# A change to a kernel

A Trainium2 kernel in raw Bass. Each change is traced through the code before it is run; then its result is given, and at the end why.

## The inputs

From the reference program:

~~~python
kernel_name = 'mk_flamingo_gated_d2_seqx_r8_715ac1'
~~~

The reference program's inputs, by name, type and shape:

~~~text
x: float32 [8, 128, 256]
ctx_2048: float32 [8, 128, 256]
g_xattn: float32 [2]
g_ffn: float32 [2]
L0_xattn_Wq: float32 [256, 256]
L0_xattn_bq: float32 [256]
L0_xattn_Wk: float32 [256, 256]
L0_xattn_bk: float32 [256]
L0_xattn_Wv: float32 [256, 256]
L0_xattn_bv: float32 [256]
L0_xattn_Wo: float32 [256, 256]
L0_xattn_bo: float32 [256]
L0_ffn_router_w: float32 [256, 8]
L0_ffn_gate_w: float32 [8, 256, 512]
L0_ffn_up_w: float32 [8, 256, 512]
L0_ffn_down_w: float32 [8, 512, 256]
L1_xattn_q_w: float32 [256, 256]
L1_xattn_q_b: float32 [256]
L1_xattn_k_w: float32 [256, 256]
L1_xattn_k_b: float32 [256]
L1_xattn_v_w: float32 [256, 256]
L1_xattn_v_b: float32 [256]
L1_xattn_k_img_w: float32 [256, 256]
L1_xattn_k_img_b: float32 [256]
L1_xattn_v_img_w: float32 [256, 256]
L1_xattn_v_img_b: float32 [256]
L1_xattn_o_w: float32 [256, 256]
L1_xattn_o_b: float32 [256]
L1_xattn_norm_q_w: float32 [256]
L1_xattn_norm_k_w: float32 [256]
L1_xattn_norm_k_img_w: float32 [256]
L1_ffn_ln1_w: float32 [256]
L1_ffn_ln2_w: float32 [256]
L1_ffn_wq: float32 [256, 2048]
L1_ffn_wk: float32 [256, 2048]
L1_ffn_wv: float32 [256, 2048]
L1_ffn_wo: float32 [2048, 256]
L1_ffn_gate_w: float32 [16, 256]
L1_ffn_eg_w: float32 [16, 176, 256]
L1_ffn_eu_w: float32 [16, 176, 256]
L1_ffn_ed_w: float32 [16, 256, 176]
L1_ffn_sg_w: float32 [352, 256]
L1_ffn_su_w: float32 [352, 256]
L1_ffn_sd_w: float32 [256, 352]
~~~

## The kernel

This version passes the check below. Parts that the changes do not touch are left out, as marked.

~~~python
from contextlib import ExitStack
import concourse.bass as bass
from concourse import mybir
F32 = mybir.dt.float32
F32R = mybir.dt.float32r
BF16 = mybir.dt.bfloat16
ALU = mybir.AluOpType
ACT = mybir.ActivationFunctionType
AX = mybir.AxisListType
B, S, D = 8, 128, 256
P = 128
T = B * S
C = D // P
XH, XD = 16, 16
AH, AD = 16, 128
E0, I0 = 8, 512
E1, I1, SI = 16, 176, 352
TOPK = 6
HALF = T // 2
# ... lines 20 to 26 stand in the diff
    def __init__(self, eng, sem):
        self.eng, self.sem, self.base, self.n = eng, sem, 0, 0
    def link(self, ins):
        self.n += 1
        ins.then_inc(self.sem, 1)
        self.eng.wait_ge(self.sem, self.base + self.n)
    def leave(self, start, steps, count):
        assert self.n == steps, (self.n, steps)
        self.base, self.n = start + count * steps, 0
def after(eng, sem, n):
    if isinstance(n, int) and n <= 0:
        return
    eng.wait_ge(sem, n)
def build(nc, ctx_d, x_d, wx_d, vec_d, gate_d, rw0_d, rw1_d, moe0_d, moe1_d, attn_d, out_d):
    stack = ExitStack()
    with stack:
        def sb(name, shape, dt=F32, where=None):
            return (where or stack).enter_context(nc.sbuf_tensor(name, shape, dt))
        def sem(name):
            return stack.enter_context(nc.semaphore(name))
        PS = stack.enter_context(nc.psum_tensor("PS", [P, 8, 512], F32))
        X = sb("X", [P, B, D])
        WX = [sb(f"WX{i}", [P, C, 4 * D]) for i in range(2)]
        head_rows = sb("head_rows", [P, HT])
        vecs = sb("vecs", [P, len(VEC), D])
        gates = sb("gates", [P, 4])
        tg = sb("tg", [P, 4])
        ident = sb("ident", [P, P])
        identb = sb("identb", [P, P], BF16)
# ... lines 56 to 65 stand in the diff
        rstd = sb("rstd", [P, B])
        mhalf = sb("mhalf", [P, B])
# ... lines 68 to 73 stand in the diff
        cT = [sb(f"cT{i}", [P, C, S], where=a) for i in range(2)]
        kvs = sb("kvs", [P, 2 * D], where=a)
# ... lines 76 to 81 left out
        probT = sb("probT", [P, XH, S], where=a)
        mx = sb("mx", [P, XH], where=a)
        rden = sb("rden", [P, XH], where=a)
        cx = sb("cx", [P, XH, XD], where=a)
# ... lines 86 to 94 stand in the diff
        wh = [sb(f"wh{i}", [P, 3 * D], F32R, f) for i in range(2)]
        wl = [sb(f"wl{i}", [P, 3 * D], F32R, f) for i in range(2)]
# ... lines 97 to 101 left out
        lg = sb("lg", [P, B, E1], where=f)
        pr = sb("pr", [P, B, E1], where=f)
        wk = sb("wk", [P, B, E1], where=f)
        cw = sb("cw", [P, B, E1 + 2], where=f)
        cr = sb("cr", [P, B, E1 + 2], where=f)
        top8 = sb("top8", [P, B, 8], where=f)
        red = sb("red", [P, B], where=f)
        cw3 = sb("cw3", [P, B, 3, 32], BF16, f)
        fxn = [sb(f"fxn{i}", [P, D], where=f) for i in range(2)]
# ... lines 111 to 126 left out
        rsum = sb("rsum", [P, B], where=g)
        causal = sb("causal", [P, S], where=g)
# ... lines 129 to 134 stand in the diff
        pool_turns, stats_done, rstd_done = sem("pool_turns"), sem("stats_done"), sem("rstd_done")
        dve_chain, pool_chain = sem("dve_chain"), sem("pool_chain")
        phase_end = sem("phase_end")
        class Xs:
            def __init__(s, n):
# ... lines 140 to 148 left out
                s.normed = sem(f"x{n}_normed")
# ... lines 150 to 154 left out
        class Fs:
            def __init__(s, n):
# ... lines 157 to 159 left out
                s.tlo = sem(f"f{n}_tlo")
                s.lg_done = sem(f"f{n}_lg_done")
                s.lg_out = sem(f"f{n}_lg_out")
                s.ex_done = sem(f"f{n}_ex_done")
# ... lines 164 to 166 left out
                s.w_in = sem(f"f{n}_w_in")
                s.w_in1 = sem(f"f{n}_w_in1")
                s.w_split = sem(f"f{n}_w_split")
                s.g_done = sem(f"f{n}_g_done")
                s.u_done = sem(f"f{n}_u_done")
                s.c_done = sem(f"f{n}_c_done")
                s.d_done = sem(f"f{n}_d_done")
                s.silu_done = sem(f"f{n}_silu_done")
# ... lines 175 to 178 left out
                s.acc_done = sem(f"f{n}_acc_done")
                s.y_out = sem(f"f{n}_y_out")
                s.yt_done = sem(f"f{n}_yt_done")
# ... lines 182 to 188 stand in the diff
            sem(k) for k in ("aw_split", "ring_done", "ring_act", "ring_dve", "ahi_done"))
        masked, aexp_done, norm_done, wo_done = (sem(k) for k in ("masked", "aexp_done", "norm_done", "wo_done"))
        ay_out, ayt_done, ay_free = (sem(k) for k in ("ay_out", "ayt_done", "ay_free"))
        block = stack.enter_context(nc.Block())
        def pool_wait(pool, sm_, n):
            after(pool, sm_, n)
            if not isinstance(n, int):
                pool.sem_inc(pool_turns, 1)
        def barrier(eng, k):
            eng.drain().then_inc(phase_end, 1)
            eng.wait_ge(phase_end, 5 * k)
# ... lines 200 to 217 left out
        def xattn_pe(pe, L):
# ... lines 219 to 239 left out
            def scores(par, j):
# ... lines 241 to 373 left out
        def ln_stats(dve, ch, src, use):
            for b in range(B):
                i = nc.vector.bn_stats(st[:, b, :], src[:, b, :])
            ch.link(i)
            for b in range(B):
                i = nc.vector.bn_aggr(mv[:, b, :], st[:, b, :])
            ch.link(i)
            nc.vector.tensor_scalar(ms[:, :].unsqueeze(2), mv[:, :, 1:2], LN_EPS, None, ALU.add).then_inc(stats_done, 1)
            dve.wait_ge(rstd_done, use)
        def ln_scale(out, src, b):
            return nc.vector.tensor_scalar(out, src, mv[:, b, 0:1], rstd[:, b:b + 1], ALU.subtract, ALU.mult)
        def power(pool, use):
            pool.wait_ge(stats_done, use)
            nc.gpsimd.tensor_tensor(rstd[:, :], ms[:, :], mhalf[:, :], ALU.pow).then_inc(rstd_done, 1)
# ... lines 388 to 460 left out
        def xattn_pool(pool, L):
            s = xs[L]
            def norm(b, part, src, ready):
                base = 6 * b + 3 * part
# ... lines 465 to 469 left out
                nc.gpsimd.tensor_tensor(src, src, vec(("nk1", "nq1")[part]), ALU.mult).then_inc(s.normed, 1)
                pool.sem_inc(s.pool_steps, 1)
# ... lines 472 to 490 left out
        def xattn_sp(sp, L):
# ... lines 492 to 505 stand in the diff
                after(pe, lo_done, b - 1)
                for c in range(C):
                    m = nc.tensor.transpose(PS[:, b % 2, c * P:(c + 1) * P], src[b % 2][:, c * P:(c + 1) * P], ident[:, :])
                m.then_inc(done, 1)
        def columns_act(act, done, hi_done):
            for b in range(B):
                act.wait_ge(done, b + 1)
                nc.scalar.activation(tT[:, :, b * S:(b + 1) * S], PS[:, b % 2, 0:D].rearrange("p (c s) -> p c s", c=C), ACT.Copy)
                nc.scalar.activation(tTh[:, :, b * S:(b + 1) * S], PS[:, b % 2, 0:D].rearrange("p (c s) -> p c s", c=C), ACT.Copy).then_inc(hi_done, 1)
        def columns_lo(dve, b, hi_done, lo_done):
            dve.wait_ge(hi_done, b + 1)
            split_lo(tTl[:, :, b * S:(b + 1) * S], PS[:, b % 2, 0:D].rearrange("p (c s) -> p c s", c=C), tTh[:, :, b * S:(b + 1) * S]).then_inc(lo_done, 1)
        def route_pe(pe, L):
# ... lines 519 to 522 left out
            for b in range(B):
                pe.wait_ge(s.tlo, b + 1)
                for c in range(C):
                    m = nc.tensor.matmul(PS[:, 2, b * E1:b * E1 + n], tT[:, c, b * S:(b + 1) * S], rw[:, c, lo_:hi_], start=(c == 0), stop=(c == C - 1))
            m.then_inc(s.lg_done, 1)
# ... lines 528 to 532 left out
        def route_act(act, L):
            s = fs[L]
            n = (E0, E1)[L]
            act.wait_ge(s.lg_out, 1)
            nc.scalar.activation(pr[:, :, 0:n], lg[:, :, 0:n], ACT.Exp, scale=(-1.0, 1.0)[L]).then_inc(s.ex_done, 1)
            act.wait_ge(s.ct_done, 1)
            nc.scalar.activation(cwT[:, :], PS[0:rows, 3, :].bitcast(BF16), ACT.Copy).then_inc(s.cwt_ready, 1)
        def route_dve(dve, L, ch):
# ... lines 541 to 544 left out
            def wide(x):
                return x.unsqueeze(2).broadcast_to([P, B, n])
# ... lines 547 to 581 stand in the diff
                if part == 2:
                    last.then_inc(s.cw_done, 1)
                    break
                ch.link(last)
                ch.link(v.tensor_tensor(cr[:, :, 0:full], src, cw3[:, :, part, 0:full], ALU.subtract))
                src = cr[:, :, 0:full]
        def loop_tiles(eng, J, body):
            body(0, 0, 0)
            body(1, 1, 0)
            pairs = (J - 2) // 2
# ... lines 592 to 602 left out
        def experts_pe(pe, L, J):
# ... lines 604 to 606 left out
            def down(u, half, par):
                pe.wait_ge(s.lo_done, u + 1)
                for c in range(C):
                    w0 = 2 * D + c * P
                    m = three(pe, acc(half, c), wh[par][:, w0:w0 + P], wl[par][:, w0:w0 + P], hhh[half][:, :], hhl[half][:, :], False, False, skip_group_check=True)
                m.then_inc(s.d_done, 1)
            def tile(j, par, cnt):
                pe.wait_ge(s.w_split, 3 * j + 3)
                for half in range(2):
                    u = 2 * j + half
                    t0 = half * HALF
                    for mat, bank, done, free in ((0, 0, s.g_done, s.silu_done), (1, 1, s.u_done, s.a_done)):
                        after(pe, free, u)
                        for c in range(C):
                            w0 = mat * D + c * P
# ... lines 622 to 633 left out
        def experts_act(act, L, J):
            s = fs[L]
            def tile(j, par, cnt):
                for half in range(2):
                    u = 2 * j + half
                    act.wait_ge(s.g_done, u + 1)
                    after(act, s.a_done, u - 1)
                    nc.scalar.activation(act_s[half][:, :], PS[:, 0, :], ACT.Silu).then_inc(s.silu_done, 1)
                    act.wait_ge(s.h_done, u + 1)
                    after(act, s.d_done, u - 1)
                    nc.scalar.activation(hhh[half][:, :], hh[half][:, :], ACT.Copy).then_inc(s.hi_done, 1)
            loop_tiles(act, J, tile)
        def experts_dve(dve, L, J):
            s = fs[L]
            def tile(j, par, cnt):
                for half in range(2):
                    u = 2 * j + half
                    dve.wait_ge(s.u_done, u + 1)
                    dve.wait_ge(s.silu_done, u + 1)
                    nc.vector.tensor_tensor(act_s[half][:, :], act_s[half][:, :], PS[:, 1, :], ALU.mult).then_inc(s.a_done, 1)
                    dve.wait_ge(s.a_done, u + 1)
                    dve.wait_ge(s.c_done, u + 1)
                    nc.vector.tensor_tensor(hh[half][:, :], act_s[half][:, :], PS[:, 2, :], ALU.mult).then_inc(s.h_done, 1)
                    dve.wait_ge(s.hi_done, u + 1)
                    split_lo(hhl[half][:, :], hh[half][:, :], hhh[half][:, :]).then_inc(s.lo_done, 1)
            loop_tiles(dve, J, tile)
        def experts_pool(pool, L, J, start=0):
            s = fs[L]
            def tile(j, par, cnt):
                pool_wait(pool, (s.w_in, s.w_in1)[par], 16 * cnt + 16)
                if not (isinstance(j, int) and j == 0):
                    pool_wait(pool, s.d_done, 2 * j - 2)
                nc.gpsimd.tensor_copy(wh[par][:, :], wraw[par][:, :]).then_inc(s.w_split, 1)
                nc.gpsimd.tensor_copy(selj[par][:, :], sel[:, bass.ds(j * P, P)]).then_inc(s.w_split, 1)
                pool_wait(pool, s.w_split, 3 * j + 2)
                nc.gpsimd.tensor_tensor(wl[par][:, :], wraw[par][:, :], wh[par][:, :].bitcast(F32), ALU.subtract).then_inc(s.w_split, 1)
            loop_tiles(pool, J, tile)
        def experts_sp(sp, L, J, w_d):
            s = fs[L]
            def tile(j, par, cnt):
                after(sp, s.w_split, 3 * j - 3)
                sp.dma_start(wraw[par][:, :], w_d[bass.ds(j, 1), :, :].rearrange("a p n -> (a p) n")).then_inc((s.w_in, s.w_in1)[par], 16)
            loop_tiles(sp, J, tile)
        def rows_pe(pe, acc_ready, done, free):
            pe.wait_ge(acc_ready, 4)
            for b in range(B):
                after(pe, free, b - 1)
                for c in range(C):
                    m = nc.tensor.transpose(PS[:, b % 2, c * P:(c + 1) * P], yT[:, c, b * S:(b + 1) * S], ident[:, :])
                m.then_inc(done, 1)
        def acc_act(act, acc_done, out):
            for half in range(2):
# ... lines 686 to 691 stand in the diff
                w, bank = which * D, PS[:, si % 4, :]
                for c in range(C):
                    m = three(pe, bank, ah[par][:, w + c * P:w + (c + 1) * P], al[par][:, w + c * P:w + (c + 1) * P],
                              tTh[:, c, half * HALF:(half + 1) * HALF], tTl[:, c, half * HALF:(half + 1) * HALF], c == 0, c == C - 1)
# ... lines 696 to 703 left out
            def pairs(lhs, rhs, half, si):
# ... lines 705 to 713 left out
            def wo(h, par):
                pe.wait_ge(aw_split, 4 * h + 4)
                for half in range(2):
                    for c in range(C):
                        w0 = 2 * D + c * P
# ... lines 719 to 813 left out
        def attn_dve(dve, ch):
# ... lines 815 to 822 left out
            def mask(h, half, r, si, d):
                dve.wait_ge(ring_done, r + 1)
                part = sm[:, 4 * half:4 * half + 4, :]
# ... lines 826 to 831 left out
            def norm(h, half):
                dve.wait_ge(aexp_done, 8 * h + 4 * half + 4)
                part = sm[:, 4 * half:4 * half + 4, :]
# ... lines 835 to 837 left out
            def head(h, par, last=False):
                r, si, n = PRE_RING + h * PER_RING, PRE_RING, 1 - par
                d = PRE_RD + PER_R * h
                step, vt = (1, 4) if last else (2, 10)
# ... lines 842 to 860 left out
        def attn_pool(pool):
            def split(h, par, dst, src, n, k):
                nc.gpsimd.tensor_copy(ah[par][:, dst:dst + n], araw[par][:, src:src + n]).then_inc(aw_split, 1)
                pool_wait(pool, aw_split, 4 * h + k + 1)
                nc.gpsimd.tensor_tensor(al[par][:, dst:dst + n], araw[par][:, src:src + n], ah[par][:, dst:dst + n].bitcast(F32), ALU.subtract).then_inc(aw_split, 1)
# ... lines 866 to 878 left out
        def attn_sp(sp):
            def load(par, src):
                sp.dma_start(araw[par][:, :], src).then_inc(aw_in[par], 16)
            load(0, attn_d[0])
            load(1, attn_d[1])
            with sp.Fori(1, AH // 2) as i:
                for par in range(2):
                    h = 2 * i + par
# ... lines 887 to 894 stand in the diff
            for L in range(2):
                sp.dma_start(WX[L][:, :, :], wx_d[L]).then_inc(wx_in, 16)
            sp.dma_start(vecs[:, :, :].rearrange("p a d -> p (a d)"), vec_d.partition_broadcast(P)).then_inc(vec_in, 16)
            sp.dma_start(gates[:, :], gate_d.partition_broadcast(P)).then_inc(vec_in, 16)
            sp.dma_start(rw[:, :, 0:E0], rw0_d).then_inc(vec_in, 16)
# ... lines 900 to 906 stand in the diff
            attn_sp(sp)
            barrier(sp, 4)
            experts_sp(sp, 1, J1, moe1_d)
            for b in range(B):
                sp.wait_ge(fs[1].tile_out, b + 1)
                sp.dma_start(out_d[b], X[:, b, :]).then_inc(out_done, 16)
            sp.wait_ge(out_done, 16 * B)
        @block.gpsimd
        def _(pool):
# ... lines 916 to 923 stand in the diff
            gp.affine_select(out=head_rows[:, :], in_=head_rows[:, :], compare_op=ALU.is_ge, fill=0.0, base=0,
                             pattern=[[-XD, HT]], channel_multiplier=1).then_inc(const_done, 1)
            pool.wait_ge(const_done, 3)
# ... lines 927 to 959 stand in the diff
            nc.scalar.activation(tg[:, :], gates[:, :], ACT.Tanh).then_inc(tg_done, 1)
# ... lines 961 to 970 stand in the diff
            columns_act(act, t_done, thi_done)
            attn_act(act)
            for half in range(2):
                for c in range(C):
                    act.wait_ge(wo_done, AH + 1)
                    nc.scalar.activation(ayT[:, c, half * HALF:(half + 1) * HALF], acc(half, c), ACT.Copy).then_inc(ay_out, 1)
            barrier(act, 4)
# ... lines 978 to 980 left out
            acc_act(act, fs[1].acc_done, fs[1].y_out)
        @block.tensor
        def _(pe):
# ... lines 984 to 993 stand in the diff
            columns_pe(pe, gxn, n_done, t_done, tlo_done)
            attn_pe(pe)
# ... lines 996 to 1001 left out
            barrier(pe, 4)
# ... lines 1003 to 1005 left out
            rows_pe(pe, fs[1].y_out, fs[1].yt_done, fs[1].y_free)
        @block.vector
        def _(dve):
# ... lines 1009 to 1015 stand in the diff
                ch.link(v.memset(rank8[:, e:e + 1], float(E0 - e)))
# ... lines 1017 to 1020 left out
            barrier(dve, 1)
            def normed(b, s_n, s_hi, s_lo, make):
                make(b)
                if b:
# ... lines 1025 to 1041 stand in the diff
            xattn_dve(dve, 1, ch)
            barrier(dve, 3)
            ln_stats(dve, ch, X, 4)
            for b in range(B):
                ch.link(ln_scale(Z[:, b, :], X[:, b, :], b))
            def row_scales(use, tmp):
                for b in range(B):
                    scale = mean_square(Z[:, b, :], tmp[:, :], ms[:, b:b + 1])
                    if b < B - 1:
                        ch.link(scale)
                scale.then_inc(stats_done, 1)
                dve.wait_ge(rstd_done, use)
            def scaled(out, b, weight):
                return v.scalar_tensor_tensor(out=out[b % 2][:, :], in0=Z[:, b, :], scalar=rstd[:, b:b + 1], in1=vec(weight), op0=ALU.mult, op1=ALU.mult)
            row_scales(5, gjunk)
            for b in range(B):
                after(dve, t_done, b - 1)
                normed(b, n_done, thi_done, tlo_done, lambda b: scaled(gxn, b, "ln1").then_inc(n_done, 1))
            dve.wait_ge(const_done, 6)
            attn_dve(dve, ch)
            for b in range(B):
                dve.wait_ge(ayt_done, b + 1)
                v.tensor_tensor(Z[:, b, :], PS[:, b % 2, 0:D], Z[:, b, :], ALU.add).then_inc(ay_free, 1)
            dve.wait_ge(ay_free, B)
            barrier(dve, 4)
            s = fs[1]
            row_scales(6, fjunk)
            for b in range(B):
                after(dve, s.t_done, b - 1)
                normed(b, s.n_done, s.thi, s.tlo, lambda b: scaled(fxn, b, "ln2").then_inc(s.n_done, 1))
            route_dve(dve, 1, ch)
            experts_dve(dve, 1, J1)
            for b in range(B):
                dve.wait_ge(s.yt_done, b + 1)
                v.tensor_tensor(Z[:, b, :], PS[:, b % 2, 0:D], Z[:, b, :], ALU.add).then_inc(s.y_free, 1)
                dve.wait_ge(s.y_free, b + 1)
                v.scalar_tensor_tensor(out=X[:, b, :], in0=Z[:, b, :], scalar=tg[:, 3:4], in1=X[:, b, :], op0=ALU.mult, op1=ALU.add).then_inc(s.tile_out, 1)
def kernel(**inputs):
# ... lines 1080 to 1083 left out
    def columns(m):
        return m.reshape(C, P, -1).transpose(1, 0, 2)
    def cross(k, v, q, o):
        return columns(np.concatenate([m.T for m in (k, v, q, o)], axis=1))
    def expert_tiles(gate, up, down, J):
        pad = ((0, J * P - gate.shape[0]), (0, 0))
# ... lines 1090 to 1097 stand in the diff
        "x": a["x"],
        "wx": np.stack([cross(*(a["L0_xattn_" + k] for k in ("Wk", "Wv", "Wq", "Wo"))),
                        cross(*(a["L1_xattn_" + k] for k in ("k_img_w", "v_img_w", "q_w", "o_w")))]),
        "vec": np.concatenate([a[k] for k in (
            "L0_xattn_bk", "L0_xattn_bv", "L0_xattn_bq", "L0_xattn_bo", "L1_xattn_k_img_b", "L1_xattn_v_img_b",
            "L1_xattn_q_b", "L1_xattn_o_b", "L1_xattn_norm_k_img_w", "L1_xattn_norm_q_w", "L1_ffn_ln1_w", "L1_ffn_ln2_w")]),
# ... lines 1104 to 1110 stand in the diff
        "attn": np.concatenate(heads + [a["L1_ffn_wo"].reshape(AH, P, D)], axis=2),
    }
    arrays = {k: np.ascontiguousarray(v) for k, v in arrays.items()}
# ... lines 1114 to 1118 left out
~~~

## The check

Each version is built for the chip and then run in the instruction-level simulator with its race detector on. The run must end, and the outputs must be finite and agree with the reference within bounds. A version can fail by a data race, a semaphore race, a deadlock, NaN or inf, wrong values, a read of memory that it has not written, or a refusal by the build. The simulator fills memory that was never written with NaN and refuses most reads of bytes that still belong to an earlier tile.

## Change 1, to the kernel above

~~~diff
--- before.py
+++ after.py
@@ -20,7 +20,8 @@
 NEG = -3.0e38
 LN_EPS, RMS_EPS = 1e-5, 1e-6
 HT = P // XD
-J0 = E0 * I0 // P
+SLOTS = T // P + E0 - 1
+EW = 2 * C * I0 + I0 // P * D
 J1 = -(-(E1 * I1 + SI) // P)
 VEC = ["bk0", "bv0", "bq0", "bo0", "bk1", "bv1", "bq1", "bo1", "nk1", "nq1", "ln1", "ln2"]
 class Chain:
@@ -56,10 +57,12 @@
         zeros = sb("zeros", [P, 512], F32R)
         rank8 = sb("rank8", [P, E0])
         rw = sb("rw", [P, C, E0 + E1])
-        tT = sb("tT", [P, C, T])
-        tTh = sb("tTh", [P, C, T], F32R)
-        tTl = sb("tTl", [P, C, T], F32R)
-        Z = sb("Z", [P, B, D])
+        sel = sb("sel", [3 * 32, J1 * P], BF16)
+        expert_ids = sb("expert_ids", [P, E0])
+        upto = sb("upto", [P, E0, E0])
+        earlier = sb("earlier", [P, P])
+        ones = sb("ones", [P, P])
+        tile_ids = sb("tile_ids", [P, SLOTS])
         st = sb("st", [P, B, 6])
         mv = sb("mv", [P, B, 2])
         ms = sb("ms", [P, B])
@@ -68,6 +71,8 @@
         kms = sb("kms", [P, 4])
         def vec(name):
             return vecs[:, VEC.index(name), :]
+        w0 = ExitStack()
+        WE = sb("WE", [P, E0, EW], where=w0)
         a = ExitStack()
         xn = sb("xn", [P, D], where=a)
         xT = sb("xT", [P, C, S], where=a)
@@ -86,9 +91,40 @@
         cxT = sb("cxT", [P, C, S], where=a)
         otmp = sb("otmp", [P, D], where=a)
         a.close()
+        e = ExitStack()
+        FX = sb("FX", [P, B, D], where=e)
+        rT = sb("rT", [P, C, T], where=e)
+        xs_s = [sb(f"xs_s{i}", [P, D], where=e) for i in range(2)]
+        xsT = [sb(f"xsT{i}", [P, C, P], where=e) for i in range(2)]
+        gs = [sb(f"gs{i}", [P, I0], where=e) for i in range(2)]
+        hs = sb("hs", [P, I0], where=e)
+        hT = sb("hT", [P, I0 // P, P], where=e)
+        y_s = [sb(f"y_s{i}", [P, D], where=e) for i in range(2)]
+        YG = sb("YG", [P, B, D], where=e)
+        route = sb("route", [P, B, E0], where=e)
+        rexp = sb("rexp", [P, B, E0], where=e)
+        hot = sb("hot", [P, B + 1, E0], where=e)
+        rmax = sb("rmax", [P, B], where=e)
+        rfirst = sb("rfirst", [P, B], where=e)
+        place = sb("place", [P, B + 1, E0], where=e)
+        more_than = sb("more_than", [P, E0, E0], where=e)
+        tiles_of = sb("tiles_of", [P, E0], where=e)
+        ends = sb("ends", [P, E0], where=e)
+        starts = sb("starts", [P, E0], where=e)
+        below = sb("below", [P, SLOTS, E0], where=e)
+        posf = sb("posf", [P, B], where=e)
+        pos = sb("pos", [P, B], mybir.dt.uint32, e)
+        exf = sb("exf", [P, SLOTS], where=e)
+        ex = sb("ex", [P, SLOTS], mybir.dt.int32, e)
+        e.close()
+        w0.close()
+        l1 = ExitStack()
+        tT = sb("tT", [P, C, T], where=l1)
+        tTh = sb("tTh", [P, C, T], F32R, l1)
+        tTl = sb("tTl", [P, C, T], F32R, l1)
+        Z = sb("Z", [P, B, D], where=l1)
         f = ExitStack()
         rows = 3 * 32
-        sel = sb("sel", [rows, J0 * P], BF16, f)
         selj = [sb(f"selj{i}", [rows, P], BF16, f) for i in range(2)]
         cwT = sb("cwT", [rows, T], BF16, f)
         wraw = [sb(f"wraw{i}", [P, 3 * D], where=f) for i in range(2)]
@@ -129,6 +165,9 @@
         gxn = [sb(f"gxn{i}", [P, D], where=g) for i in range(2)]
         gjunk = sb("gjunk", [P, D], where=g)
         g.close()
+        l1.close()
+        xs_d = nc.dram_tensor("xs_d", (SLOTS * P, D), F32).ap()
+        ys_d = nc.dram_tensor("ys_d", (SLOTS * P, D), F32).ap()
         x_in, vec_in, out_done = sem("x_in"), sem("vec_in"), sem("out_done")
         wx_in = sem("wx_in")
         const_done, tg_done = sem("const_done"), sem("tg_done")
@@ -182,7 +221,16 @@
                 s.y_free = sem(f"f{n}_y_free")
                 s.tile_out = sem(f"f{n}_tile_out")
         xs = [Xs(0), Xs(1)]
-        fs = [Fs(0), Fs(1)]
+        fs = [None, Fs(1)]
+        class Es:
+            n_done, t_done, t_free, lg_done, ex_done, hot_done, place_done, pos_done = (
+                sem("e_" + k) for k in ("n_done", "t_done", "t_free", "lg_done", "ex_done", "hot_done", "place_done", "pos_done"))
+            w_in, zero_in, scattered, gathered = (sem("e_" + k) for k in ("w_in", "zero_in", "scattered", "gathered"))
+            xs_in = [sem("e_xs_in0"), sem("e_xs_in1")]
+            y_out = [sem("e_y_out0"), sem("e_y_out1")]
+            xt_done, xt_ready, g_done, u_done, silu_done = (sem("e_" + k) for k in ("xt_done", "xt_ready", "g_done", "u_done", "silu_done"))
+            h_ready, ht_done, ht_ready, d_done, y_ready = (sem("e_" + k) for k in ("h_ready", "ht_done", "ht_ready", "d_done", "y_ready"))
+            lg_out, zeroed = sem("e_lg_out"), sem("e_zeroed")
         n_done, t_done, thi_done, tlo_done = (sem("n_" + k) for k in ("n_done", "t_done", "thi_done", "tlo_done"))
         aw_in = [sem("aw_in0"), sem("aw_in1")]
         aw_split, ring_done, ring_act, ring_dve, ahi_done = (
@@ -492,14 +540,24 @@
             s = xs[L]
             def load(par, src):
                 sp.dma_start(cT[par][:, :, :], src).then_inc(s.ctx_in[par], 16)
+            def expert_weights(e):
+                if L == 0:
+                    sp.dma_start(WE[:, e, :], moe0_d[e]).then_inc(Es.w_in, 16)
             load(0, ctx_d[0])
             load(1, ctx_d[1])
+            expert_weights(0)
+            expert_weights(1)
             for b, small_uses in ((2, 2), (3, 6), (4, 10)):
                 sp.wait_ge(s.small_done, small_uses)
                 load(b % 2, ctx_d[b])
+                expert_weights(b)
             for n in range(B - 5):
                 sp.wait_ge(s.small_done, PRE_SMALL + PER_SMALL * n + 4)
                 load((n + 5) % 2, ctx_d[n + 5])
+                expert_weights(n + 5)
+            if L == 0:
+                sp.wait_ge(Es.zeroed, 1)
+                sp.dma_start(xs_d.rearrange("(j p) n -> p j n", p=P), zeros[:, 0:D].bitcast(F32).unsqueeze(1).broadcast_to([P, SLOTS, D])).then_inc(Es.zero_in, 16)
         def columns_pe(pe, src, ready, done, lo_done):
             for b in range(B):
                 pe.wait_ge(ready, b + 1)
@@ -547,35 +605,23 @@
             dve.wait_ge(s.lg_done, 1)
             scores = PS[:, 2, 0:B * E1].rearrange("p (b e) -> p b e", e=E1)[:, :, 0:n]
             ch.link(v.memset(cw3[:, :, :, :], 0.0))
-            if L == 0:
-                v.tensor_copy(lg[:, :, 0:n], scores).then_inc(s.lg_out, 1)
-                dve.wait_ge(s.ex_done, 1)
-                ch.link(v.tensor_scalar(wk[:, :, 0:n], pr[:, :, 0:n], 1.0, None, ALU.add))
-                ch.link(v.reciprocal(pr[:, :, 0:n], wk[:, :, 0:n]))
-                ch.link(v.tensor_reduce(red[:, :], pr[:, :, 0:n], AX.X, ALU.max))
-                ch.link(v.tensor_tensor(wk[:, :, 0:n], pr[:, :, 0:n], wide(red[:, :]), ALU.is_equal))
-                ch.link(v.tensor_tensor(wk[:, :, 0:n], wk[:, :, 0:n], rank8[:, :].unsqueeze(1).broadcast_to([P, B, n]), ALU.mult))
-                ch.link(v.tensor_reduce(red[:, :], wk[:, :, 0:n], AX.X, ALU.max))
-                ch.link(v.tensor_tensor(wk[:, :, 0:n], wk[:, :, 0:n], wide(red[:, :]), ALU.is_equal))
-                ch.link(v.tensor_tensor(cw[:, :, 0:n], wk[:, :, 0:n], pr[:, :, 0:n], ALU.mult))
-            else:
-                ch.link(v.tensor_reduce(red[:, :], scores, AX.X, ALU.max))
-                v.tensor_tensor(lg[:, :, :], scores, wide(red[:, :]), ALU.subtract).then_inc(s.lg_out, 1)
-                dve.wait_ge(s.ex_done, 1)
-                ch.link(v.tensor_reduce(red[:, :], pr[:, :, :], AX.X, ALU.add))
-                ch.link(v.reciprocal(red[:, :], red[:, :]))
-                ch.link(v.tensor_tensor(pr[:, :, :], pr[:, :, :], wide(red[:, :]), ALU.mult))
-                for b in range(B):
-                    ch.link(v.max(top8[:, b, :], pr[:, b, :]))
-                ch.link(v.memset(top8[:, :, TOPK:8], -1.0))
-                for b in range(B):
-                    ch.link(v.match_replace(wk[:, b, :], top8[:, b, :], pr[:, b, :], -2.0))
-                ch.link(v.tensor_tensor(wk[:, :, :], wk[:, :, :], pr[:, :, :], ALU.not_equal))
-                ch.link(v.tensor_tensor(wk[:, :, :], wk[:, :, :], pr[:, :, :], ALU.mult))
-                ch.link(v.tensor_reduce(red[:, :], wk[:, :, :], AX.X, ALU.add))
-                ch.link(v.reciprocal(red[:, :], red[:, :]))
-                ch.link(v.memset(cw[:, :, E1:E1 + 2], 1.0))
-                ch.link(v.tensor_tensor(cw[:, :, 0:E1], wk[:, :, :], wide(red[:, :]), ALU.mult))
+            ch.link(v.tensor_reduce(red[:, :], scores, AX.X, ALU.max))
+            v.tensor_tensor(lg[:, :, :], scores, wide(red[:, :]), ALU.subtract).then_inc(s.lg_out, 1)
+            dve.wait_ge(s.ex_done, 1)
+            ch.link(v.tensor_reduce(red[:, :], pr[:, :, :], AX.X, ALU.add))
+            ch.link(v.reciprocal(red[:, :], red[:, :]))
+            ch.link(v.tensor_tensor(pr[:, :, :], pr[:, :, :], wide(red[:, :]), ALU.mult))
+            for b in range(B):
+                ch.link(v.max(top8[:, b, :], pr[:, b, :]))
+            ch.link(v.memset(top8[:, :, TOPK:8], -1.0))
+            for b in range(B):
+                ch.link(v.match_replace(wk[:, b, :], top8[:, b, :], pr[:, b, :], -2.0))
+            ch.link(v.tensor_tensor(wk[:, :, :], wk[:, :, :], pr[:, :, :], ALU.not_equal))
+            ch.link(v.tensor_tensor(wk[:, :, :], wk[:, :, :], pr[:, :, :], ALU.mult))
+            ch.link(v.tensor_reduce(red[:, :], wk[:, :, :], AX.X, ALU.add))
+            ch.link(v.reciprocal(red[:, :], red[:, :]))
+            ch.link(v.memset(cw[:, :, E1:E1 + 2], 1.0))
+            ch.link(v.tensor_tensor(cw[:, :, 0:E1], wk[:, :, :], wide(red[:, :]), ALU.mult))
             src = cw[:, :, 0:full]
             for part in range(3):
                 last = v.tensor_copy(cw3[:, :, part, 0:full], src)
@@ -686,6 +732,185 @@
                 for c in range(C):
                     act.wait_ge(acc_done, 1)
                     nc.scalar.activation(yT[:, c, half * HALF:(half + 1) * HALF], acc(half, c), ACT.Copy).then_inc(out, 1)
+        def slots(eng, body):
+            for j in range(3):
+                body(j, j % 2, (j - 3) // 2 if j % 2 else (j - 4) // 2)
+            pairs = (SLOTS - 5) // 2
+            with eng.Fori(0, pairs) as i:
+                body(2 * i + 3, 1, i)
+                body(2 * i + 4, 0, i)
+            for j in (SLOTS - 2, SLOTS - 1):
+                body(j, j % 2, pairs)
+        def is_last(j):
+            return isinstance(j, int) and j == SLOTS - 1
+        def is_first(j):
+            return isinstance(j, int) and j == 0
+        def tile_rows(d, j):
+            return d.rearrange("(j p) n -> j p n", p=P)[bass.ds(j, 1), :, :].rearrange("a p n -> (a p) n")
+        def ffn_pe(pe):
+            s = Es
+            for b in range(B):
+                pe.wait_ge(s.n_done, b + 1)
+                after(pe, s.t_free, b - 1)
+                for c in range(C):
+                    m = nc.tensor.transpose(PS[:, b % 2, c * P:(c + 1) * P], FX[:, b, c * P:(c + 1) * P], ident[:, :])
+                m.then_inc(s.t_done, 1)
+            for b in range(B):
+                pe.wait_ge(s.t_free, b + 1)
+                for c in range(C):
+                    m = nc.tensor.matmul(PS[:, 2, b * E0:(b + 1) * E0], rT[:, c, b * S:(b + 1) * S], rw[:, c, 0:E0], start=(c == 0), stop=(c == C - 1))
+            m.then_inc(s.lg_done, 1)
+            pe.wait_ge(s.hot_done, 1)
+            pl = PS[:, 3, 0:(B + 1) * E0].rearrange("p (b e) -> p b e", e=E0)
+            nc.tensor.matmul(pl, earlier[:, :], hot[:, :, :], start=True, stop=False, skip_group_check=True)
+            for b in range(B):
+                m = nc.tensor.matmul(pl[:, b + 1:B + 1, :], ones[:, :], hot[:, b, :].unsqueeze(1).broadcast_to([P, B - b, E0]),
+                                     start=False, stop=(b == B - 1), skip_group_check=True)
+            m.then_inc(s.place_done, 1)
+            def columns(par, loads):
+                pe.wait_ge(s.xs_in[par], 16 * loads)
+                for c in range(C):
+                    m = nc.tensor.transpose(PS[:, 5, c * P:(c + 1) * P], xs_s[par][:, c * P:(c + 1) * P], ident[:, :])
+                m.then_inc(s.xt_done, 1)
+            def up(e, par, mat, done):
+                w = WE[:, bass.ds(e, 1), mat * C * I0:(mat + 1) * C * I0].rearrange("p a (c n) -> p (a c) n", c=C)
+                for c in range(C):
+                    m = nc.tensor.matmul(PS[:, 2 * mat + par, :], xsT[par][:, c, :], w[:, c, :], start=(c == 0), stop=(c == C - 1))
+                m.then_inc(done, 1)
+            def turn_hidden(j):
+                pe.wait_ge(s.h_ready, j + 1)
+                for k in range(I0 // P):
+                    m = nc.tensor.transpose(PS[:, 4, k * P:(k + 1) * P], hs[:, k * P:(k + 1) * P], ident[:, :])
+                m.then_inc(s.ht_done, 1)
+            def down(j, par):
+                e = pe.value_load(ex[0:1, bass.ds(j, 1)], min_val=0, max_val=E0 - 1)
+                pe.wait_ge(s.ht_ready, j + 1)
+                w = WE[:, bass.ds(e, 1), 2 * C * I0:EW].rearrange("p a (k n) -> p (a k) n", n=D)
+                for k in range(I0 // P):
+                    m = nc.tensor.matmul(PS[:, 6 + par, 0:D], hT[:, k, :], w[:, k, :], start=(k == 0), stop=(k == I0 // P - 1))
+                m.then_inc(s.d_done, 1)
+            def tile(j, par, i):
+                e = pe.value_load(ex[0:1, bass.ds(j, 1)], min_val=0, max_val=E0 - 1)
+                pe.wait_ge(s.xt_ready, j + 1)
+                up(e, par, 0, s.g_done)
+                if not is_first(j):
+                    turn_hidden(j - 1)
+                if not is_last(j):
+                    columns(1 - par, i + 3)
+                up(e, par, 1, s.u_done)
+                if not is_first(j):
+                    down(j - 1, 1 - par)
+            pe.wait_ge(s.pos_done, 1)
+            pe.wait_ge(s.w_in, 16 * E0)
+            columns(0, 1)
+            slots(pe, tile)
+            turn_hidden(SLOTS - 1)
+            down(SLOTS - 1, (SLOTS - 1) % 2)
+        def ffn_act(act):
+            s = Es
+            for b in range(B):
+                act.wait_ge(s.t_done, b + 1)
+                nc.scalar.activation(rT[:, :, b * S:(b + 1) * S], PS[:, b % 2, 0:D].rearrange("p (c s) -> p c s", c=C), ACT.Copy).then_inc(s.t_free, 1)
+            act.wait_ge(s.lg_out, 1)
+            nc.scalar.activation(rexp[:, :, :], route[:, :, :], ACT.Exp, scale=-1.0).then_inc(s.ex_done, 1)
+            def columns(j, par):
+                act.wait_ge(s.xt_done, j + 1)
+                nc.scalar.activation(xsT[par][:, :, :].rearrange("p c s -> p (c s)"), PS[:, 5, 0:D], ACT.Copy).then_inc(s.xt_ready, 1)
+            def hidden_columns(j):
+                act.wait_ge(s.ht_done, j + 1)
+                nc.scalar.activation(hT[:, :, :].rearrange("p k s -> p (k s)"), PS[:, 4, :], ACT.Copy).then_inc(s.ht_ready, 1)
+            def tile(j, par, i):
+                act.wait_ge(s.g_done, j + 1)
+                nc.scalar.activation(gs[par][:, :], PS[:, par, :], ACT.Silu).then_inc(s.silu_done, 1)
+                if not is_first(j):
+                    hidden_columns(j - 1)
+                if not is_last(j):
+                    columns(j + 1, 1 - par)
+            columns(0, 0)
+            slots(act, tile)
+            hidden_columns(SLOTS - 1)
+        def ffn_dve(dve, ch):
+            s, v = Es, nc.vector
+            ln_stats(dve, ch, X, 2)
+            for b in range(B):
+                ln_scale(FX[:, b, :], X[:, b, :], b).then_inc(s.n_done, 1)
+            ch.link(v.memset(hot[:, B, :], 0.0))
+            dve.wait_ge(s.lg_done, 1)
+            v.tensor_copy(route[:, :, :].rearrange("p b e -> p (b e)"), PS[:, 2, 0:B * E0]).then_inc(s.lg_out, 1)
+            dve.wait_ge(s.ex_done, 1)
+            ch.link(v.tensor_scalar(rexp[:, :, :], rexp[:, :, :], 1.0, None, ALU.add))
+            ch.link(v.reciprocal(route[:, :, :], rexp[:, :, :]))
+            ch.link(v.tensor_reduce(rmax[:, :], route[:, :, :], AX.X, ALU.max))
+            ch.link(v.tensor_tensor(rexp[:, :, :], route[:, :, :], rmax[:, :].unsqueeze(2).broadcast_to([P, B, E0]), ALU.is_equal))
+            ch.link(v.tensor_tensor(rexp[:, :, :], rexp[:, :, :], rank8[:, :].unsqueeze(1).broadcast_to([P, B, E0]), ALU.mult))
+            ch.link(v.tensor_reduce(rfirst[:, :], rexp[:, :, :], AX.X, ALU.max))
+            v.tensor_tensor(hot[:, 0:B, :], rexp[:, :, :], rfirst[:, :].unsqueeze(2).broadcast_to([P, B, E0]), ALU.is_equal).then_inc(s.hot_done, 1)
+            ch.link(v.tensor_scalar(rmax[:, :], rmax[:, :], tg[:, 2:3], None, ALU.mult))
+            dve.wait_ge(s.place_done, 1)
+            ch.link(v.tensor_copy(place[:, :, :].rearrange("p b e -> p (b e)"), PS[:, 3, 0:(B + 1) * E0]))
+            ch.link(v.tensor_scalar(starts[:, :], place[:, B, :], 1.0 / P, None, ALU.mult))
+            ch.link(v.tensor_tensor(more_than[:, :, :], starts[:, :].unsqueeze(2).broadcast_to([P, E0, B]),
+                                    expert_ids[:, :].unsqueeze(1).broadcast_to([P, E0, B]), ALU.is_gt))
+            ch.link(v.tensor_reduce(tiles_of[:, :], more_than[:, :, :], AX.X, ALU.add))
+            ch.link(v.tensor_tensor(more_than[:, :, :], upto[:, :, :], tiles_of[:, :].unsqueeze(1).broadcast_to([P, E0, E0]), ALU.mult))
+            ch.link(v.tensor_reduce(ends[:, :], more_than[:, :, :], AX.X, ALU.add))
+            ch.link(v.tensor_tensor(starts[:, :], ends[:, :], tiles_of[:, :], ALU.subtract))
+            ch.link(v.tensor_scalar(starts[:, :], starts[:, :], float(P), None, ALU.mult))
+            ch.link(v.tensor_tensor(place[:, 0:B, :], place[:, 0:B, :], starts[:, :].unsqueeze(1).broadcast_to([P, B, E0]), ALU.add))
+            ch.link(v.tensor_tensor(place[:, 0:B, :], place[:, 0:B, :], hot[:, 0:B, :], ALU.mult))
+            ch.link(v.tensor_reduce(posf[:, :], place[:, 0:B, :], AX.X, ALU.add))
+            ch.link(v.tensor_copy(pos[:, :], posf[:, :]))
+            ch.link(v.tensor_tensor(below[:, :, :], ends[:, :].unsqueeze(1).broadcast_to([P, SLOTS, E0]),
+                                    tile_ids[:, :].unsqueeze(2).broadcast_to([P, SLOTS, E0]), ALU.is_le))
+            ch.link(v.tensor_reduce(exf[:, :], below[:, :, :], AX.X, ALU.add))
+            ch.link(v.tensor_scalar(exf[:, :], exf[:, :], float(E0 - 1), None, ALU.min))
+            v.tensor_copy(ex[:, :], exf[:, :]).then_inc(s.pos_done, 1)
+            def output_rows(j, par, stores):
+                dve.wait_ge(s.d_done, j + 1)
+                after(dve, s.y_out[par], 16 * stores)
+                v.tensor_copy(y_s[par][:, :], PS[:, 6 + par, 0:D]).then_inc(s.y_ready, 1)
+            def tile(j, par, i):
+                dve.wait_ge(s.u_done, j + 1)
+                dve.wait_ge(s.silu_done, j + 1)
+                v.tensor_tensor(hs[:, :], gs[par][:, :], PS[:, 2 + par, :], ALU.mult).then_inc(s.h_ready, 1)
+                if not is_first(j):
+                    output_rows(j - 1, 1 - par, i + 1)
+            slots(dve, tile)
+            output_rows(SLOTS - 1, (SLOTS - 1) % 2, (SLOTS - 1) // 2)
+            dve.wait_ge(s.gathered, 16 * B)
+            for b in range(B):
+                i = v.scalar_tensor_tensor(out=X[:, b, :], in0=YG[:, b, :], scalar=rmax[:, b:b + 1], in1=X[:, b, :], op0=ALU.mult, op1=ALU.add)
+            ch.link(i)
+        def ffn_pool(pool):
+            s = Es
+            power(pool, 2)
+            pool.wait_ge(s.n_done, B)
+            pool.wait_ge(s.zero_in, 16)
+            pool.wait_ge(s.pos_done, 1)
+            for b in range(B):
+                nc.gpsimd.indirect_dma_start(xs_d, bass.IndirectOffsetOnAxis(pos[:, b:b + 1], 0), FX[:, b, :], None).then_inc(s.scattered, 16)
+            for par in range(2):
+                pool.wait_ge(s.y_out[par], 16 * ((SLOTS + 1 - par) // 2))
+            for b in range(B):
+                nc.gpsimd.indirect_dma_start(YG[:, b, :], None, ys_d, bass.IndirectOffsetOnAxis(pos[:, b:b + 1], 0)).then_inc(s.gathered, 16)
+        def ffn_sp(sp):
+            s = Es
+            def load(j, par):
+                sp.dma_start(xs_s[par][:, :], tile_rows(xs_d, j)).then_inc(s.xs_in[par], 16)
+            def store(j, par):
+                sp.wait_ge(s.y_ready, j + 1)
+                sp.dma_start(tile_rows(ys_d, j), y_s[par][:, :]).then_inc(s.y_out[par], 16)
+            def tile(j, par, i):
+                if not (isinstance(j, int) and j + 2 >= SLOTS):
+                    sp.wait_ge(s.xt_done, j + 1)
+                    load(j + 2, par)
+                if not is_first(j):
+                    store(j - 1, 1 - par)
+            sp.wait_ge(s.scattered, 16 * B)
+            load(0, 0)
+            load(1, 1)
+            slots(sp, tile)
+            store(SLOTS - 1, (SLOTS - 1) % 2)
         PRE_RING, PER_RING, PRE_RA, PRE_RD, PER_R = 6, 12, 4, 2, 6
         def attn_pe(pe):
             def proj(h, par, which, half, si):
@@ -887,8 +1112,6 @@
                     sp.wait_ge(aw_split, 4 * h - 4)
                     sp.wait_ge(ring_done, PRE_RING + (h - 2) * PER_RING)
                     load(par, attn_d[bass.ds(h, 1), :, :].rearrange("a p n -> (a p) n"))
-        Js = (J0, J1)
-        Is = (I0, I1)
         @block.sync
         def _(sp):
             sp.dma_start(X[:, :, :], x_d.rearrange("b s d -> s b d")).then_inc(x_in, 16)
@@ -900,7 +1123,7 @@
             sp.dma_start(rw[:, :, E0:E0 + E1], rw1_d).then_inc(vec_in, 16)
             xattn_sp(sp, 0)
             barrier(sp, 1)
-            experts_sp(sp, 0, J0, moe0_d)
+            ffn_sp(sp)
             barrier(sp, 2)
             xattn_sp(sp, 1)
             barrier(sp, 3)
@@ -916,8 +1139,11 @@
             gp = nc.gpsimd
             gp.memset(ident[:, :], 0.0).then_inc(pool_chain, 1)
             gp.memset(identb[:, :], 0.0).then_inc(pool_chain, 1)
-            gp.memset(head_rows[:, :], 1.0).then_inc(pool_chain, 1)
-            pool.wait_ge(pool_chain, 3)
+            for m in (head_rows, earlier, ones):
+                gp.memset(m[:, :], 1.0).then_inc(pool_chain, 1)
+            pool.wait_ge(pool_chain, 5)
+            gp.affine_select(out=earlier[:, :], in_=earlier[:, :], compare_op=ALU.is_ge, fill=0.0, base=-1,
+                             pattern=[[1, P]], channel_multiplier=-1).then_inc(pool_chain, 1)
             for m in (ident, identb):
                 gp.affine_select(out=m[:, :], in_=m[:, :], compare_op=ALU.not_equal, fill=1.0, base=0,
                                  pattern=[[-1, P]], channel_multiplier=1).then_inc(const_done, 1)
@@ -927,33 +1153,30 @@
             gp.affine_select(out=head_rows[:, :], in_=head_rows[:, :], compare_op=ALU.is_ge, fill=0.0, base=XD - 1,
                              pattern=[[XD, HT]], channel_multiplier=-1).then_inc(const_done, 1)
             xattn_pool(pool, 0)
+            gp.memset(sel[:, :], 1.0).then_inc(pool_chain, 1)
+            pool.wait_ge(pool_chain, 7)
+            for step, (base, sign) in enumerate(((0, 1), (I1 - 1, -1))):
+                for part in range(3):
+                    v = sel[32 * part:32 * part + 32, :]
+                    i = gp.affine_select(out=v, in_=v, compare_op=ALU.is_ge, fill=0.0, base=base,
+                                         pattern=[[sign, J1 * P]], channel_multiplier=-sign * I1)
+                i.then_inc(pool_chain, 1)
+                pool.wait_ge(pool_chain, 8 + step)
             barrier(pool, 1)
-            for L in range(2):
-                power(pool, 2 + 4 * L)
-                n, I, J = (E0, E1 + 2)[L], Is[L], Js[L]
-                gp.memset(sel[:, :], 1.0).then_inc(pool_chain, 1)
-                k = 4 + L * 3
-                pool.wait_ge(pool_chain, k)
-                for step, (base, sign) in enumerate(((0, 1), (I - 1, -1))):
-                    for part in range(3):
-                        v = sel[32 * part:32 * part + 32, 0:J * P]
-                        i = gp.affine_select(out=v, in_=v, compare_op=ALU.is_ge, fill=0.0, base=base,
-                                             pattern=[[sign, J * P]], channel_multiplier=-sign * I)
-                    i.then_inc(pool_chain, 1)
-                    pool.wait_ge(pool_chain, k + step + 1)
-                experts_pool(pool, L, J)
-                if L == 0:
-                    barrier(pool, 2)
-                    xattn_pool(pool, 1)
-                    barrier(pool, 3)
-                    power(pool, 4)
-                    power(pool, 5)
-                    gp.memset(causal[:, :], 0.0).then_inc(const_done, 1)
-                    pool.wait_ge(const_done, 5)
-                    gp.affine_select(out=causal[:, :], in_=causal[:, :], compare_op=ALU.is_ge, fill=NEG, base=0,
-                                     pattern=[[-1, S]], channel_multiplier=1).then_inc(const_done, 1)
-                    attn_pool(pool)
-                    barrier(pool, 4)
+            ffn_pool(pool)
+            barrier(pool, 2)
+            xattn_pool(pool, 1)
+            barrier(pool, 3)
+            power(pool, 4)
+            power(pool, 5)
+            gp.memset(causal[:, :], 0.0).then_inc(const_done, 1)
+            pool.wait_ge(const_done, 5)
+            gp.affine_select(out=causal[:, :], in_=causal[:, :], compare_op=ALU.is_ge, fill=NEG, base=0,
+                             pattern=[[-1, S]], channel_multiplier=1).then_inc(const_done, 1)
+            attn_pool(pool)
+            barrier(pool, 4)
+            power(pool, 6)
+            experts_pool(pool, 1, J1)
         @block.scalar
         def _(act):
             act.wait_ge(vec_in, 64)
@@ -961,10 +1184,7 @@
             act.wait_ge(const_done, 4)
             xattn_act(act, 0)
             barrier(act, 1)
-            columns_act(act, fs[0].t_done, fs[0].thi)
-            route_act(act, 0)
-            experts_act(act, 0, J0)
-            acc_act(act, fs[0].acc_done, fs[0].y_out)
+            ffn_act(act)
             barrier(act, 2)
             xattn_act(act, 1)
             barrier(act, 3)
@@ -984,10 +1204,7 @@
             pe.wait_ge(const_done, 2)
             xattn_pe(pe, 0)
             barrier(pe, 1)
-            columns_pe(pe, fxn, fs[0].n_done, fs[0].t_done, fs[0].tlo)
-            route_pe(pe, 0)
-            experts_pe(pe, 0, J0)
-            rows_pe(pe, fs[0].y_out, fs[0].yt_done, fs[0].y_free)
+            ffn_pe(pe)
             barrier(pe, 2)
             xattn_pe(pe, 1)
             barrier(pe, 3)
@@ -1009,7 +1226,14 @@
             v = nc.vector
             ch = Chain(dve, dve_chain)
             ch.link(v.memset(zeros[:, :].bitcast(F32), 0.0))
+            dve.sem_inc(Es.zeroed, 1)
             ch.link(v.memset(mhalf[:, :], -0.5))
+            ch.link(v.memset(upto[:, :, :], 0.0))
+            for e in range(E0):
+                v.memset(expert_ids[:, e:e + 1], float(e))
+                v.memset(upto[:, e, 0:e + 1], 1.0)
+            for j in range(SLOTS):
+                v.memset(tile_ids[:, j:j + 1], float(j))
             for i in range(2):
                 ch.link(v.memset(v17[i][:, :, :], 1.0))
             for e in range(E0):
@@ -1025,17 +1249,7 @@
                     columns_lo(dve, b - 1, s_hi, s_lo)
                 if b == B - 1:
                     columns_lo(dve, b, s_hi, s_lo)
-            s = fs[0]
-            ln_stats(dve, ch, X, 2)
-            for b in range(B):
-                after(dve, s.t_done, b - 1)
-                normed(b, s.n_done, s.thi, s.tlo, lambda b: ln_scale(fxn[b % 2][:, :], X[:, b, :], b).then_inc(s.n_done, 1))
-            route_dve(dve, 0, ch)
-            experts_dve(dve, 0, J0)
-            for b in range(B):
-                dve.wait_ge(s.yt_done, b + 1)
-                v.scalar_tensor_tensor(out=X[:, b, :], in0=PS[:, b % 2, 0:D], scalar=tg[:, 2:3], in1=X[:, b, :], op0=ALU.mult, op1=ALU.add).then_inc(s.y_free, 1)
-            dve.wait_ge(s.y_free, B)
+            ffn_dve(dve, ch)
             barrier(dve, 2)
             for i in range(2):
                 ch.link(v.memset(v17[i][:, :, :], 1.0))
@@ -1090,8 +1304,8 @@
         g, u, d = (np.pad(m, pad) for m in (gate, up, down))
         cols = [m.reshape(J, P, C, P).transpose(0, 3, 2, 1).reshape(J, P, D) for m in (g, u)]
         return np.concatenate(cols + [d.reshape(J, P, D)], axis=2)
-    def rows_of(w):
-        return w.transpose(0, 2, 1).reshape(-1, D)
+    def by_partition(w):
+        return w.reshape(E0, -1, P, w.shape[2]).transpose(0, 2, 1, 3).reshape(E0, P, -1)
     heads = [a["L1_ffn_" + k].reshape(C, P, AH, AD).transpose(2, 1, 0, 3).reshape(AH, P, D) for k in ("wq", "wk", "wv")]
     arrays = {
         "ctx": a["ctx_2048"].transpose(2, 0, 1).reshape(C, P, B, S).transpose(2, 1, 0, 3),
@@ -1104,7 +1318,7 @@
         "gate": np.concatenate([a["g_xattn"], a["g_ffn"]]),
         "rw0": columns(a["L0_ffn_router_w"]),
         "rw1": columns(a["L1_ffn_gate_w"].T),
-        "moe0": expert_tiles(rows_of(a["L0_ffn_gate_w"]), rows_of(a["L0_ffn_up_w"]), a["L0_ffn_down_w"].reshape(-1, D), J0),
+        "moe0": np.concatenate([by_partition(a["L0_ffn_" + k]) for k in ("gate_w", "up_w", "down_w")], axis=2),
         "moe1": expert_tiles(np.concatenate([a["L1_ffn_eg_w"].reshape(-1, D), a["L1_ffn_sg_w"]]),
                              np.concatenate([a["L1_ffn_eu_w"].reshape(-1, D), a["L1_ffn_su_w"]]),
                              np.concatenate([a["L1_ffn_ed_w"].transpose(0, 2, 1).reshape(-1, D), a["L1_ffn_sd_w"].T]), J1),
~~~

### Trace

1. Hunks in order.
   - Constants: `SLOTS`, `EW` replace `J0`.
   - SBUF: `sel` becomes permanent; `expert_ids`, `upto`, `earlier`, `ones`, `tile_ids` are added; `tT`, `tTh`, `tTl`, `Z` move to scope `l1`; `WE` takes scope `w0`; scope `e` holds the sparse expert buffers.
   - DRAM scratch `xs_d`, `ys_d`; semaphore class `Es` replaces `Fs(0)`.
   - `xattn_sp` loads `WE` and zeroes `xs_d`.
   - `route_dve` loses its L == 0 arm.
   - `ffn_pe/act/dve/pool/sp` are new, on banks 0 to 7.
   - Pool constants and `pool_chain` counts change; `sel` is built before barrier 1.
   - DVE constants; host layout of `moe0`.

2. Sizes. T=1024, so `SLOTS` = 8+8-1 = 15; `EW` = 2048+1024 = 3072. `WE` is 8*3072*4 = 98304 bytes. Scope `e` holds about 40 KiB: `FX`, `rT`, `YG` 8 KiB each, `gs` 4, five 2 KiB sets and small ones. Permanent tensors are near 47 KiB (`X` 8, `WX` 16, `vecs` 12, `sel` 6.25, and small ones). That gives about 185 KiB against 208 usable. Scope `a` is partly left out; its printed members are smaller than `e`. In `l1` plus `f`, `sel` leaves `f`, which offsets the new permanent tensors; `l1` plus `g` grows by them, about 7.6 KiB.

3. Overlays. Does `WE` share bytes with live data while it is loaded in cross attention 0? `a` opens while `w0` is open, so they are disjoint. `e` reuses `a` after barrier 1; `a` returns after barrier 2, where `v17` is filled again. `l1` reuses `WE`, and its first printed user, `Z`, is written after barrier 3. The five drains separate them.

4. Pool counts. `ident`, `identb`, then three memsets make 5, and the wait is 5. The `earlier` select makes 6 and the `sel` memset 7, wait 7; the two select steps give 8 and 9, waits 8 and 9. In the rewritten Pool code the `power` uses are 2, 4, 5, 6, as before.

5. Weights. Loads are 0, 1, then 2, 3, 4, then 5, 6, 7: eight, and PE waits `16 * E0` = 128, the full total. `by_partition` turns [8,256,512] into (c,n) columns, 1024 per matrix, and down into 4*256. The slices `mat * C * I0` and `2 * C * I0` agree. PE reads `rw` without its own wait; ACT waited `vec_in` 64 before barrier 1, which covers all four DMAs.

6. Zeroing. `dve.sem_inc(Es.zeroed, 1)` is a sequencer increment. Could it run before the memset of `zeros` lands? `ch.link` waits on the memset's own increment first. The DMA shapes are both [128,15,256]. Pool waits `zero_in` 16 before the scatter.

7. Router. The transpose of b waits `t_free` b-1, so the bank b%2 reader of b-2 is finished. Logits use bank 2. `route`, `rexp`, `rmax`, `rfirst` are chained. `hot[:, B]` is memset under the chain before `hot_done`. `rmax` is scaled by `tg` after its compare, and the later `hot` read sits behind `place_done`, which PE raises only after `hot_done`.

8. Positions. `earlier[p,i]` keeps 1 where i-p-1 >= 0, so its transpose counts strictly earlier tokens. The first matmul starts all 72 columns of bank 3. For b=0 it adds `hot[0]` to blocks 1..8, for b=7 to block 8 only; sizes B-b match. Block 8 holds totals. Is the start clearing anything needed? Only the first matmul carries it, and the Trainium skill's PSUM page says later ones add where the bit is set.
   Counting k in 0..7 with n/128 > k gives ceil(n/128), at most 8. The tile sum is at most floor((1024+8*127)/128) = 15. `ends` is inclusive through `upto`; `starts` is 128 times the exclusive sum. `ex` counts ends <= j, clamped to 7. Positions are unique and below 1920. The unlinked memsets of `expert_ids`, `upto`, `tile_ids` are drained at barrier 1, and the `upto` zero fill is linked before its ones.

9. Loop indices. j=0,1,2 give i=-2,-1,-1. The loop covers i=0..4, j=3..12; then j=13,14 with i=5. PE `columns(1 - par, i + 3)`: j=0 asks load 1 of par 1, j=1 load 2 of par 0, j=3 load 3 of par 0, j=13 load 8 of par 0 (slot 14). All match. DVE stores `i + 1`: j=1 gives 0, j=3 gives 1, j=14 gives 6; the tail 7. Slots 0..12 even are 7.

10. SP. `load(j+2)` waits `xt_done` j+1, so slot j has been read and its load completed; one load per semaphore is in flight. At j=12 slot 14 is loaded. `store(j-1)` waits `y_ready` j. Does it block a needed load? Slot j+1 was issued in trip j-1, so PE reaches `down(j-1)`. No cycle shows. ACT order silu, hidden, columns follows PE order gate, hidden, columns.

11. PSUM reuse. Gate(j) in bank par waits `xt_ready` j+1, raised after silu(j-1), hence after silu(j-2). Bank 2+par: the up matmul follows `h_ready` j, past the multiply of j-2. Bank 5: `xt_ready` j+1. Bank 4: `ht_ready` j-1 was awaited in the previous trip. Bank 6+par: `down(j-1)` follows `h_ready` j, and DVE issued output_rows(j-3) before that multiply; the Trainium skill's PSUM page calls the VectorE queue strict FIFO. Banks 2 and 3 at slot 0 sit behind `pos_done`.

12. SBUF reuse. `hs` for j is written after `u_done` j+1, and PE issues turn_hidden(j-1) before that matmul; matmuls complete in program order by the TensorE page. `gs[par]`: PE awaited `h_ready` j-1 before gate(j). `hT`: `ht_done` j follows down(j-2). `xsT[1-par]`: `xt_done` j+2 follows both matmuls of j-1. `y_s`: guarded by `y_out`.

13. Scatter and gather. Pool waits `n_done` 8, `zero_in`, `pos_done`; SP waits 128 on `scattered`. Gathers wait 8*16 and 7*16 stores, matching even and odd slots of 15. DVE waits 128 before `YG`. Empty rows are zeros, and idle slots compute with expert 7 to zero. Both indirect DMAs are from gpsimd, as needed. Moving the score after the linear down projection keeps the value.

14. Weighing. No fault is found. The riskiest access is `down` rewriting bank 6/7, closed by `pe.wait_ge(s.h_ready, j + 1)` behind DVE's order. What remains is unseen space in scope `a` and the builder's handling of register-indexed `WE`. The forecast is a pass.

Verdict before the run: it passes the check (chance of passing: 80 in 100).

### Result

The version passed the check.

## Why change 1 passed

A near version deadlocked:

~~~text
DeadlockException: Deadlock detected!
simulate(): machine quiescent with 52 timeline(s) still parked — deadlock:
  core 0 I-1303: parked on SemWait { wait: SyncWait { sync_type: semaphore, id: 206, ant_name: Some("ring_done"), wait_mode: sem_ge_imm, wait_value: Some(1), wait_reg: None }, receive_overhead_ns: 8 }
  core 0 I-3364: parked on SemWait { wait: SyncWait { sync_type: semaphore, id: 205, ant_name: Some("aw_split"), wait_mode: sem_ge_imm, wait_value: Some(2), wait_reg: None }, receive_overhead_ns: 29 }
[cut]
~~~

From that version to this one:

~~~diff
--- before.py
+++ after.py
@@ -1171,5 +1171,5 @@
             power(pool, 5)
             gp.memset(causal[:, :], 0.0).then_inc(const_done, 1)
-            pool.wait_ge(const_done, 6)
+            pool.wait_ge(const_done, 5)
             gp.affine_select(out=causal[:, :], in_=causal[:, :], compare_op=ALU.is_ge, fill=NEG, base=0,
                              pattern=[[-1, S]], channel_multiplier=1).then_inc(const_done, 1)
@@ -1272,5 +1272,5 @@
                 after(dve, t_done, b - 1)
                 normed(b, n_done, thi_done, tlo_done, lambda b: scaled(gxn, b, "ln1").then_inc(n_done, 1))
-            dve.wait_ge(const_done, 7)
+            dve.wait_ge(const_done, 6)
             attn_dve(dve, ch)
             for b in range(B):
~~~

The place that could most easily have broken is the count of `const_done` in the rewritten Pool block. From the code, the two `affine_select` calls on `ident` and `identb` give 2, and the two on `head_rows` give 3 and 4. The new `earlier` select raises `pool_chain` instead. The `causal` memset then gives 5, which `pool.wait_ge(const_done, 5)` meets, and the `causal` select gives 6, which `dve.wait_ge(const_done, 6)` meets.

The near version waits for 6 and 7. Its Pool wait stands between the fifth increment and the only instruction that could make the sixth, so it can never end. DVE's wait for 7 cannot be met either.

Pool then never reaches `attn_pool`, where `split` raises `aw_split`. The message shows a wait for `aw_split` at 2 and one for `ring_done` at 1, which fits. That they follow from the Pool stop is likely: the parked `const_done` waits are not in the printed part, and the engines are not named. The deciding rule comes from the code: a wait above all increments that can precede it never ends.

The sparse expert stage holds too. Loads, stores and parities agree over 15 slots. `pe.wait_ge(s.h_ready, j + 1)`, with DVE's in-order queue, protects banks 6 and 7 before reuse.

On a chip. No chip run of this version is shown, and a pass in the simulator leaves that open.

The trace in hindsight. The forecast was right. Steps 9 to 13 decided it, with the slot counts, bank reuse and gather totals; all recount correctly. The gap is in step 4: it recounted `pool_chain` but never `const_done`, whose waits of 2, 3, 4, 5 and 6 sit around the edited constants and where the near version failed. The result settles, for the build and simulator, the two doubts of step 14: space with scope `a` partly unseen, and `WE` indexed by a register. The space part of steps 2 and 3 rested on left-out tensors.

To carry over. When a change adds setup instructions and rewrites the block that holds their waits, recount every semaphore that the block raises, and check that each wait's value can be reached by increments that do not themselves stand behind that wait.
